# A change to a kernel

A Trainium2 kernel in raw Bass. Each change is traced through the code before it is run; then its result is given, and at the end why.

## The inputs

The reference program's inputs, by name, type and shape:

~~~text
L0_attn_hidden_states: float32 [8, 256, 256]
L0_attn_Wq: float32 [2048, 256]
L0_attn_Wk: float32 [2048, 256]
L0_attn_Wv: float32 [4096, 256]
L0_attn_Wo: float32 [256, 4096]
L0_attn_Wq_conv: float32 [2048, 128, 4]
L0_attn_bq_conv: float32 [2048]
L0_attn_Wk_conv: float32 [2048, 128, 4]
L0_attn_bk_conv: float32 [2048]
L0_attn_Wg: float32 [16, 256]
L0_attn_bg: float32 [16]
L0_attn_Wb: float32 [16, 256]
L0_attn_bb: float32 [16]
L0_ffn_gate_w: float32 [256, 7]
L0_ffn_expert_bias: float32 [7]
L0_ffn_shared_w1: float32 [1, 256, 256]
L0_ffn_shared_w2: float32 [1, 128, 256]
L0_ffn_routed_w1: float32 [7, 256, 256]
L0_ffn_routed_w2: float32 [7, 128, 256]
L1_attn_w_qkv: float32 [768, 256]
L1_attn_w_swiglu: float32 [2048, 256]
L1_attn_w_out: float32 [256, 1024]
L1_ffn_gate_w: float32 [8, 256]
L1_ffn_w1: float32 [8, 176, 256]
L1_ffn_w2: float32 [8, 176, 256]
L1_ffn_w3: float32 [8, 256, 176]
L1_ffn_sw1: float32 [352, 256]
L1_ffn_sw2: float32 [352, 256]
L1_ffn_sw3: float32 [256, 352]
L2_attn_wq: float32 [256, 256]
L2_attn_bq: float32 [256]
L2_attn_wk: float32 [256, 256]
L2_attn_bk: float32 [256]
L2_attn_wv: float32 [256, 256]
L2_attn_bv: float32 [256]
L2_attn_wo: float32 [256, 256]
L2_attn_bo: float32 [256]
L2_ffn_Wsh_up: float32 [2, 256, 128]
L2_ffn_Wsh_down: float32 [2, 128, 256]
L2_ffn_Wrt_up: float32 [16, 256, 128]
L2_ffn_Wrt_down: float32 [16, 128, 256]
L2_ffn_W_router: float32 [256, 16]
L3_attn_Wq: float32 [16, 256]
L3_attn_Wk: float32 [16, 256]
L3_attn_Wog: float32 [256, 256]
L3_attn_Wig: float32 [256, 256]
L3_attn_g_weight: float32 [256]
L3_ffn_W_router: float32 [8, 256]
L3_ffn_W_sgate: float32 [1, 256]
L3_ffn_Ws_gate_up: float32 [256, 1408]
L3_ffn_Ws_down: float32 [704, 256]
L3_ffn_We_gate_up: float32 [8, 256, 352]
L3_ffn_We_down: float32 [8, 176, 256]
~~~

## The kernel

This version passes the check below. Parts that the changes do not touch are left out, as marked.

~~~python
import concourse.bass as bass
from concourse import mybir
from contextlib import ExitStack
F32 = mybir.dt.float32
F32R = mybir.dt.float32r
BF16 = mybir.dt.bfloat16
I32 = mybir.dt.int32
F16 = mybir.dt.float16
ACT = mybir.ActivationFunctionType
ALU = mybir.AluOpType
AX = mybir.AxisListType
P = 128
B, S, D = 8, 256, 256
T = B * S
NT = T // P
KC = D // P
W = 512
NW = T // W
LN_EPS = 1e-5
L0_E, L0_F = 7, 128
L0_CAP = max(1, T // L0_E)
SHIFTS = (26, 22, 18, 14, 10, 6, 2, 0)
# ... lines 23 to 34 left out
PIECE = HEAD_COLS // PIECES
# ... lines 36 to 40 left out
NH, HD = 32, 8
# ... lines 42 to 45 left out
GK, GC = 16, 32
# ... lines 47 to 52 left out
        self.J, self.act, self.scale = J, act, scale
# ... lines 54 to 60 left out
        self.hid = F // self.HC
# ... lines 62 to 68 left out
        self.steps = NW * J
# ... lines 70 to 85 left out
        (self.pieces, self.steps, self.ln, self.tr, self.l0, self.moe, self.rt, self.added, self.blocks, self.xd, self.gates) = before
# ... lines 87 to 96 left out
EXPERTS = NW * L0_E
EARLY_UPS = 2 * len(SHIFTS) + NW
# ... lines 99 to 108 left out
def build(nc, d, out):
    with ExitStack() as ctx:
# ... lines 111 to 115 left out
        class Region:
            def __init__(self, lo, hi):
                self.hi, self.at = hi, lo
            def put(self, name, shape, dt=F32):
                t = nc.alloc_sbuf_tensor_at(name, shape, dt, offset=self.at)
                self.at += size_of(shape, dt)
                assert self.at <= self.hi, (name, self.at - self.hi)
                return t
        main = Region(-(-nc.sbuf_base // 64) * 64, nc.sbuf_usable_end)
        X = main.put('X', [P, NT, D])
        XTH = main.put('XTH', [P, KC, T], F32R)
        xtl = main.at
        XTL = main.put('XTL', [P, KC, T], F32R)
        RAW = main.put('RAW', [P, RAW_SLOTS, RAW_COLS])
        IDZ = main.put('IDZ', [P, S])
        TAB = main.put('TAB', [P, 2, P])
        ID, BLK, ONE = TAB[:, 0, :], TAB[0:112, 1, 0:112], TAB[0:112, 1, 112:113]
        ONE16 = main.put('ONE16', [P, 16])
        CSH = main.put('CSH', [112, len(SHIFTS)], I32)
        RWS = main.put('RWS', [P, 4, KC, 64], F32R)
        HALVES = main.put('HALVES', [32, 16])
        SEVEN = main.put('SEVEN', [P, 2 * NT], I32)
# ... lines 138 to 144 stand in the diff
        SD = main.put('SD', [P, 2 * NT])
        NB = main.put('NB', [P, NT])
        RS = main.put('RS', [P, 2 * NT])
        TRB = main.put('TRB', [P, 2, P], BF16)
        IOH = main.put('IOH', [P, P], F16)
        IDH = main.put('IDH', [P, NT], F16)
        M128 = main.put('M128', [P, NT])
        RST = main.put('RST', [P, 16, NT])
        W12 = main.put('W12', [P, 2, NT])
        SGT = main.put('SGT', [P, NT])
        POSI = main.put('POSI', [P, 2 * NT], I32)
        IDX = main.put('IDX', [P, NBP], I32)
        EBI = main.put('EBI', [1, NBP], I32)
        xn0 = main.at
        XN = main.put('XN', [P, NT, D])
        a0, a1 = main.at, nc.sbuf_usable_end
        r = Region(a0, a1)
        WH = r.put('WH', [P, FFNW], F32R)
        WL = r.put('WL', [P, FFNW], F32R)
        HID = r.put('HID', [P, L0_E, T])
        sc0 = r.at
        SC = r.put('SC', [112, T])
        sg0 = r.at
        SG = r.put('SG', [112, T], BF16)
# ... lines 169 to 171 left out
        SCW = Region(sg0, r.at).put('SCW', [P, NT, 112])
        CB = r.put('CB', [P, NT, 16])
        SM = r.put('SM', [P, 3, NT])
        LO, CAND, INC = (r.put(n, [112, 1], I32) for n in ('LO', 'CAND', 'INC'))
        CNT, FLG, NF = (r.put(n, [112, 1]) for n in ('CNT', 'FLG', 'NF'))
        LEAST = r.put('LEAST', [P, 8])
        LEFT = r.put('LEFT', [P, 8])
# ... lines 179 to 194 stand in the diff
        MCR = r.put('MCR', [P, 3 * P + 2 * NT + 16 * NT + 16])
        r = Region(xn0, a0)
        SGS = r.put('SGS', [P, 2, W])
        SHH = r.put('SHH', [P, 2, W], F32R)
# ... lines 199 to 201 left out
        MXG = Region(xn3, a0).put('MXG', [P, XGS, D])
        r = Region(a0, a1)
# ... lines 204 to 206 left out
        PRD = Region(r.at, a1).put('PRD', [P, 2, NT, 16])
# ... lines 208 to 213 left out
        r2 = Region(m0, a1)
# ... lines 215 to 329 left out
        r = Region(xtl, xtl + size_of([P, KC, T], F32R))
        GS2, SL, OB, GJ = (r.put(n, [P, 2, 2, D]) for n in ('GS2', 'SL', 'OB', 'GJ'))
        bank = [ctx.enter_context(nc.psum_tensor(f'bank{i}', [P, W], F32)) for i in range(8)]
        dgates = nc.dram_tensor('dgates', [2 * HK + 1, T], F32).ap()
        dxn = nc.dram_tensor('dxn', [T, D], F32).ap()
        dyo = nc.dram_tensor('dyo', [NBP * P, D], F32).ap()
        def sem(name):
            return ctx.enter_context(nc.semaphore(name))
# ... lines 338 to 341 left out
        w_ready = sem('w_ready')
        x_done = sem('x_done')
        dve_step = sem('dve_step')
# ... lines 345 to 352 stand in the diff
        xn_out, shared_added, half_added = sem('xn_out'), sem('shared_added'), sem('half_added')
        x_in = [sem(f'x_in{i}') for i in range(XGS)]
        y_out = [sem(f'y_out{i}') for i in range(3)]
# ... lines 356 to 359 left out
        up_done, act_done, prod_done, h_done = sem('up_done'), sem('act_done'), sem('prod_done'), sem('h_done')
        hh_done, h_ready, down_done = sem('hh_done'), sem('h_ready'), sem('down_done')
# ... lines 362 to 433 left out
        step = Steps()
        def f32(ap):
            return ap.bitcast(F32)
# ... lines 437 to 452 left out
        def front_moments(dve, st, g):
            tiles, part = tiles_of(g)
            if st.tailed:
                dve.wait_ge(x_done, st.xd - NT + GROUP * (g + 1))
# ... lines 457 to 462 left out
            nc.vector.tensor_scalar(VE[:, part], MV[:, part, 1], LN_EPS, None, ALU.add).then_inc(ln_var, 1)
# ... lines 464 to 466 left out
        def front_deviations(dve, st, g):
            part = tiles_of(g)[1]
            dve.wait_ge(ln_sd, GROUPS * st.ln + g + 1)
            step(nc.vector.reciprocal(RS[:, part], SD[:, part]))
            nc.vector.scalar_tensor_tensor(NB[:, part], MV[:, part, 0], -1.0, RS[:, part], ALU.mult, ALU.mult).then_inc(ln_rs, 1)
        def front_norm(act, st, g):
# ... lines 473 to 477 left out
            for t in tiles_of(g)[0]:
                nc.scalar.activation(rows_of(st, t), X[:, t, :], ACT.Identity, bias=NB[:, t:t + 1],
                                     scale=RS[:, t:t + 1]).then_inc(xn_ready, 1)
# ... lines 481 to 540 left out
        def pair_high(act, o, n, p):
            act.wait_ge(turned, n * HALF + p + 1)
            nc.scalar.activation(XTH[:, :, p * 2 * P:(p + 1) * 2 * P], o[:, :].rearrange('p (k t) -> p k t', k=KC),
                                 ACT.Copy).then_inc(xt_hi, 1)
        def pair_low(dve, o, n, p):
            dve.wait_ge(xt_hi, n * HALF + p + 1)
            part = slice(p * 2 * P, (p + 1) * 2 * P)
            nc.vector.tensor_tensor(XTL[:, :, part], o[:, :].rearrange('p (k t) -> p k t', k=KC), f32(XTH[:, :, part]),
                                    ALU.subtract).then_inc(xt_lo, 1)
# ... lines 550 to 561 left out
        def best_two(lo, hi, E):
            n = hi - lo
            le, rk, cb = LE[:, lo:hi, 0:E], RK[:, lo:hi, 0:E], CB[:, lo:hi, 0:E]
            most = SM[:, 2, lo:hi]
            wide = most.unsqueeze(2).to_broadcast([P, n, E])
            order = ORD[:, 0:E].unsqueeze(1).to_broadcast([P, n, E])
            for src, dst in ((le, rk), (cb, cb)):
                step(nc.vector.tensor_reduce(most, src, AX.X, ALU.max))
                step(nc.vector.tensor_tensor(dst, src, wide, ALU.is_ge))
                step(nc.vector.tensor_tensor(dst, dst, order, ALU.mult))
                step(nc.vector.tensor_reduce(most, dst, AX.X, ALU.max))
                step(nc.vector.tensor_tensor(dst, dst, wide, ALU.is_equal))
                if dst is rk:
                    step(nc.vector.scalar_tensor_tensor(cb, rk, -4.0, le, ALU.mult, ALU.add))
            step(nc.vector.tensor_tensor(rk, rk, cb, ALU.add))
# ... lines 577 to 583 stand in the diff
            last.then_inc(l0_turned, 1)
        def count0_tensor(pe, st, n):
            pe.wait_ge(flags, len(SHIFTS) * st.l0 + n + 1)
            nc.tensor.matmul(bank[4][0:112, 0:1], BLK, FLG[:, :], start=True, stop=True).then_inc(nflags, 1)
        def least0_tensor(pe, st):
            pe.wait_ge(l0_made, 6 * st.l0 + 4)
            nc.tensor.transpose(bank[5][:, 0:112], f32(LOW[:, :]), ID[0:112, 0:112]).then_inc(l0_turned, 1)
        def ranks0_tensor(pe, st):
            n = L0_E * NT
            pe.wait_ge(l0_made, 6 * st.l0 + 5)
# ... lines 594 to 620 stand in the diff
        def route0_vector(dve, st):
            dve.wait_ge(r_logits, HALF * (st.rt + 1))
            nc.vector.tensor_tensor(LG[:, :, 0:8], bank[4][:, 0:NT * 16].rearrange('p (t e) -> p t e', e=16)[:, :, 0:8],
                                    EB[:, :].unsqueeze(1).to_broadcast([P, NT, 8]), ALU.add).then_inc(l0_made, 1)
            dve.wait_ge(l0_sigmoid, st.l0 + 1)
            best_two(0, NT, L0_E)
            le, rk, cb = (t[:, :, 0:L0_E] for t in (LE, RK, CB))
            step(nc.vector.tensor_tensor(cb, le, rk, ALU.mult))
            step(nc.vector.tensor_scalar(rk, rk, 1.0, None, ALU.subtract))
            step(nc.vector.tensor_tensor(cb, cb, rk, ALU.add))
            for half in range(2):
                tiles = slice(8 * half, 8 * half + 8)
                nc.vector.tensor_copy(SCW[:, tiles, :].rearrange('p t (e r) -> p t e r', r=16),
# ... lines 634 to 640 stand in the diff
                                         accum_out=CNT[:, :]))
            nc.vector.tensor_scalar(FLG[:, :], CNT[:, :], float(L0_CAP), None, ALU.is_ge).then_inc(flags, 1)
        def search0_least(dve, st, n):
            dve.wait_ge(nflags, len(SHIFTS) * st.l0 + n + 1)
            step(nc.vector.tensor_scalar(NF[:, :], bank[4][0:112, 0:1], 1.0, 1.0, ALU.max, ALU.subtract))
            step(nc.vector.tensor_scalar(INC[:, :], NF[:, :], float(1 << SHIFTS[n]), None, ALU.mult))
# ... lines 647 to 667 stand in the diff
            step(nc.vector.tensor_tensor(flat(KEPT), flat(KEPT), total(1), ALU.subtract))
            step(nc.vector.tensor_tensor(flat(KEPT), flat(KEPT), total(2), ALU.add))
            product(EARLY_UPS + 1)
# ... lines 671 to 680 stand in the diff
            ff = st.f
            pe.wait_ge(w_ready, st.pieces + j + 1)
            for m in range(2):
                for k in range(KC):
# ... lines 685 to 687 left out
        def down_tensor(st, j, a, first, final, low=6):
            col = j * st.f.cols + st.f.cols - D
            for u in range(W // P):
                hid = slice(u * P, (u + 1) * P)
                last = mm3(bank[low + u // 2][:, (u % 2) * D:(u % 2 + 1) * D],
                           (HH[:, a, hid], HL[:, LOW_SLOT[a], hid]), (WH[:, col:col + D], WL[:, col:col + D]),
                           first and u % 2 == 0, final and u % 2 == 1)
            last.then_inc(down_done, 1)
        def round_tensor(pe, st, i):
            ff = st.f
            before = at(nc.tensor, i, ff.J, st.steps)
            for j in range(ff.J):
                up_tensor(pe, st, j, j % 2, at(nc.tensor, i, W, 0)).then_inc(up_done, 1)
                if j:
                    pe.wait_ge(h_ready, before + j)
# ... lines 703 to 705 left out
        def last_down(pe, st, count):
            pe.wait_ge(h_ready, count)
            down_tensor(st, st.f.J - 1, (st.f.J - 1) % 2, False, True)
        def round_scalar(act, st, i):
            ff = st.f
            before = at(nc.scalar, i, ff.J, st.steps)
            for j in range(ff.J):
                act.wait_ge(up_done, before + (j + 1))
                nc.scalar.activation(GS[:, j % 2, :], bank[j % 2][:, :], ff.act).then_inc(act_done, 1)
                if j >= 2:
                    act.wait_ge(down_done, before + (j - 1))
                act.wait_ge(h_done, before + (j + 1))
                nc.scalar.activation(HH[:, j % 2, :], HF[:, j % 2, :], ACT.Copy).then_inc(hh_done, 1)
        def round_vector(dve, st, i):
            ff = st.f
            before = at(nc.vector, i, ff.J, st.steps)
            for j in range(ff.J):
                a = j % 2
                dve.wait_ge(act_done, before + (j + 1))
                nc.vector.tensor_tensor(HF[:, a, :], GS[:, a, :], bank[2 + a][:, :], ALU.mult).then_inc(h_done, 1)
                if j == 0 and not isinstance(i, int):
                    dve.wait_ge(down_done, before)
                    add_result(st, nc.vector.snap(i * (W // P) - W // P)).then_inc(x_done, 1)
                if j >= 2:
                    dve.wait_ge(down_done, before + (j - 1))
                dve.wait_ge(hh_done, before + (j + 1))
                nc.vector.tensor_tensor(HL[:, LOW_SLOT[a], :], HF[:, a, :], f32(HH[:, a, :]), ALU.subtract).then_inc(h_ready, 1)
        def add_result(st, tile, low=6):
            for q in range(2):
                x = X[:, bass.ds(tile + 2 * q, 2), :]
                last = nc.vector.scalar_tensor_tensor(x, bank[low + q][:, :].rearrange('p (t d) -> p t d', t=2),
                                                      st.f.scale, x, ALU.mult, ALU.add)
            return last
        def rounds(eng, one_round, st):
            one_round(eng, st, 0)
            with eng.Fori(1, NW) as i:
                one_round(eng, st, i)
        def aft_tensor(pe, st):
            pe.wait_ge(xt_lo, st.tr * HALF)
            rounds(pe, round_tensor, st)
            last_down(pe, st, st.steps + NW * st.f.J)
        def aft_vector(dve, st):
            rounds(dve, round_vector, st)
# ... lines 749 to 755 stand in the diff
            front_tensor(pe, st)
            def up(s):
                w, j = (s, 0) if s < NW else expert_of(s - NW)
                if s >= 2:
                    pe.wait_ge(h_done, st.steps + s - 1)
                up_tensor(pe, st, j, s % 2, w * W).then_inc(up_done, 1)
            def shared_out(w):
                pe.wait_ge(h_ready, st.steps + w + 1)
# ... lines 764 to 787 stand in the diff
            up(2)
            scores0_tensor(pe, st, 1)
            up(3)
            for n in range(SEARCH):
                if n < NW:
                    shared_out(n)
                up(NW + 2 * n)
                up(NW + 2 * n + 1)
                count0_tensor(pe, st, n)
            up(EARLY_UPS)
            least0_tensor(pe, st)
# ... lines 799 to 815 stand in the diff
            route0_scalar(act, st)
            def silu(s):
                act.wait_ge(up_done, st.steps + s + 1)
                nc.scalar.activation(GS[:, s % 2, :], bank[s % 2][:, :], ACT.Silu).then_inc(act_done, 1)
            def shared_high(w):
                if w >= 2:
                    act.wait_ge(down_done, st.steps + w - 1)
                act.wait_ge(h_done, st.steps + w + 1)
                nc.scalar.activation(HH[:, w % 2, :], HF[:, w % 2, :], ACT.Copy).then_inc(hh_done, 1)
# ... lines 825 to 831 stand in the diff
            scores0_kept(act, st, 0, 0)
            shared_high(0)
            silu(2)
            scores0_kept(act, st, 1, 0)
            shared_high(1)
            silu(3)
            for n in range(SEARCH):
                if n < 2:
# ... lines 840 to 858 stand in the diff
            def product(s):
                w, j = (s, 0) if s < NW else expert_of(s - NW)
                o = HID[:, j - 1, w * W:(w + 1) * W] if j else HF[:, s % 2, :]
                dve.wait_ge(act_done, st.steps + s + 1)
                nc.vector.tensor_tensor(o, GS[:, s % 2, :], bank[2 + s % 2][:, :], ALU.mult).then_inc(h_done, 1)
            def shared_low(w):
                if w >= 2:
                    dve.wait_ge(down_done, st.steps + w - 1)
                dve.wait_ge(hh_done, st.steps + w + 1)
                nc.vector.tensor_tensor(HL[:, LOW_SLOT[w % 2], :], HF[:, w % 2, :], f32(HH[:, w % 2, :]), ALU.subtract).then_inc(h_ready, 1)
# ... lines 869 to 888 stand in the diff
            shared_low(0)
            scores0_kept(dve, st, 1, 1)
            shared_low(1)
            for n in range(SEARCH):
                if n:
                    product(NW - 1 + 2 * n)
                search0_flags(dve, st, n)
                if n == 0:
                    product(2)
                    product(3)
                product(NW + 2 * n)
# ... lines 900 to 903 left out
                search0_least(dve, st, n)
            product(EARLY_UPS - 1)
            keep0_flags(dve, st)
# ... lines 907 to 932 stand in the diff
        def slots_of(st, e_major, E):
            return bank[COUNT][:, e_major * 256:e_major * 256 + E * NT].rearrange('p (e t) -> p e t', t=NT)
        def moe_logits(pe, st, p):
# ... lines 936 to 949 left out
        def logits_high(act, st, p):
# ... lines 951 to 953 left out
            nc.scalar.activation(LGS[:, p % 2, :], bank[p % 2][0:32, 0:2 * P], ACT.Copy).then_inc(lg_sb, 1)
# ... lines 955 to 965 left out
        def shared_down(pe, st, s):
# ... lines 967 to 969 left out
            pe.wait_ge(h_ready, st.steps + s + 1)
            if j == 0 and st.added + w:
                pe.wait_ge(shared_added, st.added + w)
            for u in range(W // P):
                hid = slice(u * P, (u + 1) * P)
# ... lines 975 to 977 left out
            last.then_inc(down_done, 1)
# ... lines 979 to 991 left out
        def moe_tensor(pe, st):
# ... lines 993 to 1019 left out
            def up(b, col):
                n = st.blocks + b
                pe.wait_ge(b_xlo, n + 1)
                if b >= 2:
                    pe.wait_ge(b_hid, n - 1)
                for k in range(KC):
                    part = bass.ds(col + k * (m.piece if m.gated else P), F2)
                    x = slice(k * P, (k + 1) * P)
                    last = mm3(bank[UP_BANK[b % 2]][:, 0:F2], (GH[:, b % DEEP, x], GL[:, b % DEEP, x]), (MWH[:, part], MWL[:, part]),
                               k == 0, k == KC - 1)
                last.then_inc(b_up, 1)
# ... lines 1031 to 1039 left out
            def down(b, col):
# ... lines 1041 to 1044 left out
                for c in range(m.HC):
                    part = bass.ds(col + c * m.piece + (F2 if m.gated else KC * P), D)
# ... lines 1047 to 1087 left out
        def shared_scalar(act, st, s):
            a = s % 2
            act.wait_ge(up_done, st.steps + s + 1)
            nc.scalar.activation(SGS[:, a, :], bank[a][:, :], st.m.act).then_inc(act_done, 1)
            if st.m.gated:
                act.wait_ge(h_done, st.gates + s + 1)
            else:
                act.wait_ge(act_done, st.steps + s + 1)
            nc.scalar.activation(SHH[:, a, :], SGS[:, a, :], ACT.Copy).then_inc(hh_done, 1)
# ... lines 1097 to 1100 left out
        def pieces_high(act, st, lo, hi):
            for j in range(lo, hi):
# ... lines 1103 to 1105 left out
                nc.scalar.activation(MWH[:, at_:at_ + cols], RAW[:, n % RAW_SLOTS, 0:cols], ACT.Copy).then_inc(w_hi, 1)
        def moe_scalar(act, st):
# ... lines 1108 to 1113 left out
            if m.E + 1 == 9 and st.name == 'L3':
                nc.scalar.activation(SGT[:, :].unsqueeze(2), bank[LOGIT][:, 0:256].rearrange('p (t e) -> p t e', e=16)[:, :, 8:9], ACT.Sigmoid).then_inc(sg_done, 1)
                act.wait_ge(sg_done, st.moe - 3)
# ... lines 1117 to 1123 left out
            def high(b):
                act.wait_ge(b_turned, st.blocks + b + 1)
                nc.scalar.activation(GH[:, b % DEEP, :], bank[X_BANK[b % 2]][:, 0:D], ACT.Copy).then_inc(b_xhi, 1)
# ... lines 1127 to 1133 left out
            def hidden_high(b):
                n = st.blocks + b
                act.wait_ge(b_hturned, n + 1)
                nc.scalar.activation(HTH[0:m.hid, b % DEEP, 0:m.HC, :],
                                     bank[TURNED_BANK[b % 2]][0:m.hid, 0:m.HC * P].rearrange('p (c t) -> p c t', t=P),
                                     ACT.Copy).then_inc(b_hhi, 1)
# ... lines 1140 to 1146 left out
            if not m.gated:
                nc.scalar.sem_inc(b_act, m.blocks)
# ... lines 1149 to 1178 left out
        def moe_shift(dve, st):
# ... lines 1180 to 1183 left out
            nc.vector.tensor_tensor(ML1[:, :, 0:E], lg, MS[:, 0, :].unsqueeze(2).to_broadcast([P, NT, E]), ALU.subtract).then_inc(routed, 1)
# ... lines 1185 to 1222 left out
        def moe_hot(dve, st, c):
# ... lines 1224 to 1232 left out
            nc.vector.tensor_tensor(BHOT[:, c % 2, :, :], LOH[:, cols].unsqueeze(2).to_broadcast([P, CHUNK, P]),
                                    IOH[:, :].unsqueeze(1).to_broadcast([P, CHUNK, P]), ALU.is_equal).then_inc(r_hot, 1)
# ... lines 1235 to 1246 left out
        def shared_vector(dve, st, s):
            a = s % 2
            dve.wait_ge(act_done, st.steps + s + 1)
            if st.m.gated:
                nc.vector.tensor_tensor(SGS[:, a, :], SGS[:, a, :], bank[2 + a][:, :], ALU.mult).then_inc(h_done, 1)
            dve.wait_ge(hh_done, st.steps + s + 1)
            nc.vector.tensor_tensor(SHL[:, a, :], SGS[:, a, :], f32(SHH[:, a, :]), ALU.subtract).then_inc(h_ready, 1)
        def shared_add(dve, st, w):
            dve.wait_ge(down_done, st.steps + st.m.J * (w + 1))
# ... lines 1256 to 1266 left out
        def combine(dve, st, t):
            n = NT * st.moe + t
            x = X[:, t, :]
            if t % (W // P) == 0:
                dve.wait_ge(shared_added, st.added + t // (W // P) + 1)
# ... lines 1272 to 1278 left out
            last.then_inc(x_done, 1)
        def moe_vector(dve, st):
# ... lines 1281 to 1305 left out
            def low(b):
                n = st.blocks + b
                dve.wait_ge(b_xhi, n + 1)
                nc.vector.tensor_tensor(GL[:, b % DEEP, :], bank[X_BANK[b % 2]][:, 0:D], f32(GH[:, b % DEEP, :]),
                                        ALU.subtract).then_inc(b_xlo, 1)
            def product(b):
                dve.wait_ge(b_act, st.blocks + b + 1)
                nc.vector.tensor_tensor(HB[:, b % DEEP, 0:m.F], HB[:, b % DEEP, 0:m.F], bank[UP_BANK[b % 2]][:, m.F:2 * m.F], ALU.mult).then_inc(b_hid, 1)
            def hidden_low(b):
                dve.wait_ge(b_hhi, st.blocks + b + 1)
                nc.vector.tensor_tensor(HTL[0:m.hid, b % DEEP, 0:m.HC, :],
                                        bank[TURNED_BANK[b % 2]][0:m.hid, 0:m.HC * P].rearrange('p (c t) -> p c t', t=P),
                                        f32(HTH[0:m.hid, b % DEEP, 0:m.HC, :]), ALU.subtract).then_inc(b_hlo, 1)
# ... lines 1319 to 1353 left out
        def moe_pool(pool, st):
            m = st.m
            for j in range(m.pieces):
# ... lines 1357 to 1362 left out
                nc.gpsimd.tensor_tensor(MWL[:, at_:at_ + cols], RAW[:, n % RAW_SLOTS, 0:cols], f32(MWH[:, at_:at_ + cols]),
                                        ALU.subtract).then_inc(w_ready, 1)
# ... lines 1365 to 1375 left out
            for t in range(NT):
                if t >= YGS // 2:
                    pool.wait_ge(x_done, st.xd + t - YGS // 2 + 1)
# ... lines 1379 to 1590 left out
        def attn0_pool(pool, st):
            def piece_lo(parity, slot, split):
                part = slice(slot * PIECE, (slot + 1) * PIECE)
# ... lines 1594 to 1665 left out
        def attn1_scalar(act, st):
# ... lines 1667 to 1684 left out
            for t in range(NT):
                if t >= 4:
                    act.wait_ge(aft_pool, NT + 2 * (t - 4) + 2)
                nc.scalar.activation(WF[:, t % 4, D:2 * D], QKS[:, t, D:2 * D], ACT.Exp,
                                     scale=RS[:, 2 * t + 1:2 * t + 2]).then_inc(aft_act, 1)
# ... lines 1690 to 1745 left out
        def attn2_tensor(pe, st):
# ... lines 1747 to 1794 left out
            def batch(b, prev=True, new=True, following=True):
# ... lines 1796 to 1833 left out
                def output(t):
# ... lines 1835 to 1838 left out
                    for _ in range(1):
                        for c in range(KC):
                            part = slice(t * P, (t + 1) * P)
# ... lines 1842 to 1886 left out
        def attn2_scalar(act, st):
            def high(b, c):
# ... lines 1889 to 1896 left out
            def rows(b, g):
                act.wait_ge(rows_done, at(nc.scalar, b, NG, g + 1))
                nc.scalar.activation(QKX[:, g, :, :], bank[0][:, :].rearrange('p (m t) -> p m t', m=2), ACT.Copy).then_inc(rows_sb, 1)
            def result(c, count):
                act.wait_ge(o_norm, count)
                nc.scalar.activation(OTH[:, c, :], ON[:, c, :], ACT.Copy).then_inc(o_hi, 1)
# ... lines 1903 to 1939 left out
        def attn2_vector(dve, st):
            def low(b, c):
                dve.wait_ge(qk_high, at(nc.vector, b, 4, 2 + 2 * c))
                for m in range(2):
                    nc.vector.scalar_tensor_tensor(QKL[:, m, c, :], bank[1][:, m * S:(m + 1) * S], ABIAS[:, m, c:c + 1],
                                                   f32(QKH[:, m, c, :]), ALU.add, ALU.subtract).then_inc(qk_low, 1)
# ... lines 1946 to 1958 left out
            def batch(b, prev=True, new=True, following=True):
                n0 = at(nc.vector, b, NH, 0)
                def mask(h):
                    for n, part in enumerate((slice(0, P), slice(P, TRI))):
                        last = nc.vector.tensor_tensor_reduce(out=SX[:, h % RING2, part], in0=bank[4 + h % 2][:, part], in1=FMASK[:, part],
                                                              scale=-float(HD) ** -0.5, scalar=3e38, op0=ALU.add, op1=ALU.min,
# ... lines 1965 to 1971 left out
                for u in range(NH // 2 if new else 8):
# ... lines 1973 to 1982 left out
                    for n in (2 * u, 2 * u + 1):
# ... lines 1984 to 1989 left out
                        if prev and n == 15:
                            dve.wait_ge(o_done, at(nc.vector, b, 1, 0))
                            dve.wait_ge(x_done, at(nc.vector, b, 1, st.xd - 1))
                            nc.vector.tensor_tensor(YO[:, :, :], bank[1][:, :].rearrange('p (t d) -> p t d', t=2),
                                                    BO[:, :].unsqueeze(1).to_broadcast([P, 2, D]), ALU.add).then_inc(o_bias, 1)
# ... lines 1995 to 2013 left out
        def attn2_sync(sp, st):
            for t, name in ((ABIAS, 'abias'), (FMASK, 'fmask'), (REPR, 'rep')):
                sp.dma_start(t[tuple([slice(None)] * len(t.shape))], d[name]).then_inc(ld_c, 16)
            sp.dma_start(BO[:, :], d['bo'].to_broadcast([P, D])).then_inc(ld_c, 16)
        SCORE_BANKS = (4, 5, 6, 7, 0, 1)
        def attn2_pool(pool, st):
# ... lines 2020 to 2029 left out
            def spread_sums(c, count):
                heads = slice(c * HPC, (c + 1) * HPC)
                pool.wait_ge(o_rd, count)
                nc.gpsimd.tensor_tensor(RDX[:, :, c * P:(c + 1) * P].rearrange('p t (h d) -> p t h d', d=HD),
                                        RD[:, :, heads].unsqueeze(3).to_broadcast([P, 2, HPC, HD]),
                                        ONE16[:, 0:HD].unsqueeze(1).unsqueeze(1).to_broadcast([P, 2, HPC, HD]), ALU.mult).then_inc(sums_wide, 1)
            def result_low(c, count):
                pool.wait_ge(o_hi, count)
                nc.gpsimd.tensor_tensor(OTL[:, c, :], ON[:, c, :], f32(OTH[:, c, :]), ALU.subtract).then_inc(o_lo, 1)
            def batch(b, prev=True, new=True):
# ... lines 2040 to 2045 left out
                if prev:
# ... lines 2047 to 2049 left out
                    nc.gpsimd.tensor_tensor(x, x, YO[:, :, :], ALU.add).then_inc(x_done, 1)
# ... lines 2051 to 2059 left out
        def attn3_tensor(pe, st):
# ... lines 2061 to 2089 left out
            with pe.Fori(0, B // 2) as i:
# ... lines 2091 to 2103 left out
                for a in range(2):
                    pe.wait_ge(go_lo, two + (a + 1))
                    pe.wait_ge(gg_sum, two + (a + 1))
                    for t in range(2):
                        for c in range(KC):
                            part = slice(t * P, (t + 1) * P)
# ... lines 2110 to 2112 left out
        def attn3_scalar(act, st):
            for n in range(POOL_PIECES, 10):
                slot = st.pieces + n
                act.wait_ge(raw_in[slot % RAW_SLOTS], 16 * (slot // RAW_SLOTS + 1))
                nc.scalar.activation(GWH[:, n, :], RAW[:, slot % RAW_SLOTS, 0:512], ACT.Copy).then_inc(gw_hi, 1)
# ... lines 2118 to 2120 left out
            nc.scalar.activation(GA[:, :], GKS[:, :], ACT.Sigmoid, scale=-1.0).then_inc(ga_sb, 1)
            nc.scalar.activation(GQ[:, :], bank[0][:, 0:S], ACT.Silu).then_inc(gq_sb, 1)
            for n in range(HALF):
                act.wait_ge(xg_done, n + 1)
                nc.scalar.activation(XG[:, 2 * n:2 * n + 2, :], bank[2 + n % 2][:, :].rearrange('p (t d) -> p t d', t=2),
                                     ACT.Copy).then_inc(xg_kept, 1)
            with act.Fori(0, B // 2) as i:
                two = nc.scalar.snap(i * 2)
                for a in range(2):
                    act.wait_ge(os_done, two + (a + 1))
                    act.wait_ge(go_done, two + (a + 1))
                    nc.scalar.activation(OB[:, a, :, :], bank[a][:, :].rearrange('p (t d) -> p t d', t=2), ACT.Copy).then_inc(go_kept, 1)
                for a in range(2):
                    act.wait_ge(go_turned, two + (a + 1))
                    nc.scalar.activation(GTH[:, a, :, :], bank[2 + a][:, :].rearrange('p (c t) -> p c t', c=KC), ACT.Copy).then_inc(go_hi, 1)
# ... lines 2136 to 2145 left out
        def attn3_vector(dve, st):
            dve.wait_ge(w_ready, st.pieces + POOL_PIECES)
            for n in range(POOL_PIECES, 10):
                dve.wait_ge(gw_hi, n - POOL_PIECES + 1)
                nc.vector.tensor_tensor(GWL[:, n, :], RAW[:, (st.pieces + n) % RAW_SLOTS, 0:512], f32(GWH[:, n, :]),
                                        ALU.subtract).then_inc(w_ready, 1)
            nc.vector.sem_inc(w_hi, 10 - POOL_PIECES)
            nc.vector.sem_inc(gg_sum, 2)
            nc.vector.sem_inc(os_done, 2)
            step(nc.vector.memset(KCH[:, :, :], 0.0))
            dve.wait_ge(ga_sb, 1)
            for c in range(NGC):
                part = slice(c * GC, (c + 1) * GC)
# ... lines 2159 to 2172 left out
            nc.vector.sem_inc(kch_ready, 1)
            for r, o in enumerate(SCORE_BANKS):
                dve.wait_ge(gs_done, r + 1)
                nc.vector.tensor_tensor(ATA[:, 2 * r:2 * r + 2, :, :], bank[o][:, :].rearrange('p (n b t) -> p n b t', n=2, b=B),
                                        TMASK[:, 2 * r * GC:2 * (r + 1) * GC].rearrange('p (n t) -> p n t', n=2).unsqueeze(2)
                                        .to_broadcast([P, 2, B, GC]), ALU.mult).then_inc(gs_masked, 1)
            dve.wait_ge(gs_masked, len(SCORE_BANKS))
            with dve.Fori(0, B // 2) as i:
# ... lines 2181 to 2184 left out
                for a in range(2):
                    dve.wait_ge(go_hi, two + (a + 1))
                    nc.vector.tensor_tensor(GTL[:, a, :, :], bank[2 + a][:, :].rearrange('p (c t) -> p c t', c=KC), f32(GTH[:, a, :, :]),
                                            ALU.subtract).then_inc(go_lo, 1)
# ... lines 2189 to 2202 left out
            nc.vector.sem_inc(mean_sq, 1)
            dve.wait_ge(root, 3)
            step(nc.vector.reciprocal(RS[:, 0:NT], SD[:, 0:NT]))
            for t in range(NT):
                nc.vector.scalar_tensor_tensor(X[:, t, :], OS[:, t, :], RS[:, t:t + 1], X[:, t, :], ALU.mult, ALU.add).then_inc(x_done, 1)
        def attn3_sync(sp, st):
            sp.dma_start(GMASK[:, :], d['gmask']).then_inc(ld_c, 16)
            sp.dma_start(TMASK[:, :], d['tmask']).then_inc(ld_c, 16)
            sp.dma_start(GG[:, :], d['gg'].to_broadcast([P, D])).then_inc(ld_c, 16)
# ... lines 2212 to 2219 left out
        def _(sp):
            sp.dma_start(X[:, :, :], d['x'].rearrange('(t p) d -> p t d', p=P)).then_inc(ld_x, 16)
# ... lines 2222 to 2225 left out
            sp.dma_start(EB[:, :], d['ebias'].to_broadcast([P, 8])).then_inc(ld_c, 16)
            sp.dma_start(ORD[:, :], d['order'].to_broadcast([P, 16])).then_inc(ld_c, 16)
            sp.dma_start(MCR[:, :], d['moec']).then_inc(ld_c, 16)
            for st in stages:
# ... lines 2230 to 2233 left out
                if st.kind.startswith('attn') and st.xd:
                    sp.wait_ge(x_done, st.xd)
# ... lines 2236 to 2246 left out
            for g in range(GROUPS):
                sp.wait_ge(x_done, xd - NT + GROUP * (g + 1))
                sp.dma_start(out[g * W:(g + 1) * W, :].rearrange('(t p) d -> p t d', p=P), X[:, tiles_of(g)[1], :]).then_inc(st_out, 16)
            sp.wait_ge(st_out, 16 * GROUPS)
        def split_pieces(pool, st, count, cols, hi, lo):
            for j in range(count):
# ... lines 2253 to 2257 left out
                nc.gpsimd.tensor_tensor(lo(j), slot, f32(hi(j)), ALU.subtract).then_inc(w_ready, 1)
        @block.gpsimd
        def _(pool):
            for st in stages:
                if st.xd:
                    pool.wait_ge(x_done, st.xd)
# ... lines 2264 to 2272 left out
                    split_pieces(pool, st, POOL_PIECES, 512, lambda j: GWH[:, j, :], lambda j: GWL[:, j, :])
                if st.name == 'AFT':
                    pool.wait_ge(aft_rows, 2 * NT + NT)
                if st.kind == 'ffn':
# ... lines 2277 to 2282 stand in the diff
            for st in stages:
                if st.name == 'L0':
                    l0_tensor(pe, st)
                if st.name == 'AFT':
# ... lines 2287 to 2319 left out
        def _(dve):
            dve.wait_ge(ld_c, 112)
            nc.vector.tensor_copy(TRB[:, :, :], MCR[:, 0:2 * P].rearrange('p (n m) -> p n m', n=2)).then_inc(consts, 1)
            nc.vector.tensor_copy(IOH[:, :], MCR[:, 2 * P:3 * P]).then_inc(consts, 1)
            nc.vector.tensor_copy(IDH[:, :], MCR[:, 3 * P:3 * P + NT])
            nc.vector.tensor_copy(M128[:, :], MCR[:, 3 * P + NT:3 * P + 2 * NT])
# ... lines 2326 to 2332 stand in the diff
                nc.vector.memset(SIZES[:, 2 * m.router + 1:2 * m.router + 2], float(m.base))
            nc.vector.memset(RWS[:, :, :, 48:64].bitcast(F32), 0.0)
            nc.vector.tensor_copy(RWS[:, :, :, 0:16], RWR[:, :, :, :]).then_inc(consts, 1)
            dve.wait_ge(consts, 3)
            nc.vector.tensor_copy(RWS[:, :, :, 32:48], RWR[:, :, :, :])
            nc.vector.tensor_tensor(RWS[:, :, :, 16:32], RWR[:, :, :, :], f32(RWS[:, :, :, 0:16]), ALU.subtract).then_inc(consts, 1)
            dve.wait_ge(ld_x, 16)
            for st in stages:
                if st.xd:
                    dve.wait_ge(x_done, st.xd)
                if st.name == 'L0':
# ... lines 2344 to 2454 left out
~~~

## The check

Each version is built for the chip and then run in the instruction-level simulator with its race detector on. The run must end, and the outputs must be finite and agree with the reference within bounds. A version can fail by a data race, a semaphore race, a deadlock, NaN or inf, wrong values, a read of memory that it has not written, or a refusal by the build. The simulator fills memory that was never written with NaN and refuses most reads of bytes that still belong to an earlier tile. The race detector takes semaphore waits and drains, with what follows from them, as order. Queue order serves between TensorE's matmuls and transposes, except in the row-tile case below; on another engine it does not order a compute instruction's write after an earlier compute instruction's read, whatever the distance. It also counts as data races, when nothing orders them, two engines on one PSUM bank and 32-partition quadrant, reads included; two matmuls from different row tiles of one tiling mode into one bank and quadrant; and two Pool instructions in which different Q7 cores both read or both write the same 16 partitions, the cores being counted from each operand's start partition. A wait on an engine's compute instruction covers its earlier compute instructions. Most reads of SBUF or PSUM bytes last written under another tensor's name are refused, padding included.

## Change 1, to the kernel above

~~~diff
--- before.py
+++ after.py
@@ -138,7 +138,6 @@
         SIZES = main.put('SIZES', [P, 8])
         EB = main.put('EB', [P, 8])
         ORD = main.put('ORD', [P, 16])
-        HALR = main.put('HALR', [32, 16], F32R)
         ST6 = main.put('ST6', [P, NT, 6])
         MV = main.put('MV', [P, NT, 2])
         VE = main.put('VE', [P, 2 * NT])
@@ -179,16 +178,13 @@
         EQ = r.put('EQ', [P, 2, L0_E, NT], BF16)
         LOW = r.put('LOW', [112, P], I32)
         r = Region(sc0, a1)
-        CT = r.put('CT', [32, T], F32R)
         KEPT = r.put('KEPT', [P, L0_E, NT])
         KW = r.put('KW', [P, L0_E, NT])
-        CTI = r.put('CTI', [P, NT, 32], F32R)
-        HOTS = r.put('HOTS', [32, L0_E, P], F32R)
         r = Region(xn0, a0)
         GS = r.put('GS', [P, 2, W])
         HH = r.put('HH', [P, 3, W], F32R)
         HL = r.put('HL', [P, 3, W], F32R)
-        HF = Region(xn0 + 8 * W * 4 // 2, a0).put('HF', [P, 2, W])
+        HF = Region(xn0 + 4 * W * 4, a0).put('HF', [P, 2, W])
         LOW_SLOT = (1, 2, 0)
         r = Region(xn0, a0)
         RWR = r.put('RWR', [P, 4, KC, 16])
@@ -345,8 +341,8 @@
         ln_var, ln_sd, ln_rs = sem('ln_var'), sem('ln_sd'), sem('ln_rs')
         xn_ready, turned, xt_hi, xt_lo = sem('xn_ready'), sem('turned'), sem('xt_hi'), sem('xt_lo')
         logits, lg_sb = sem('logits'), sem('lg_sb')
-        l0_made, l0_sigmoid, l0_turned, l0_copied, comb_on, sg_done = (sem(n) for n in (
-            'l0_made', 'l0_sigmoid', 'l0_turned', 'l0_copied', 'comb_on', 'sg_done'))
+        l0_made, l0_sigmoid, l0_turned, l0_copied, sg_done = (sem(n) for n in (
+            'l0_made', 'l0_sigmoid', 'l0_turned', 'l0_copied', 'sg_done'))
         shared_done = sem('shared_done')
         r_logits, routed, r_exp, r_prefix, r_hot, r_hot_read = (sem(n) for n in (
             'r_logits', 'routed', 'r_exp', 'r_prefix', 'r_hot', 'r_hot_read'))
@@ -577,7 +573,7 @@
         def scores0_tensor(pe, st, half):
             pe.wait_ge(l0_made, 6 * st.l0 + 2 + half)
             if half:
-                pe.wait_ge(l0_copied, 8 * st.l0 + 2)
+                pe.wait_ge(l0_copied, 4 * st.l0 + 2)
             for t in range(8):
                 last = nc.tensor.transpose(bank[4 + t // 4][0:112, (t % 4) * P:(t % 4 + 1) * P],
                                            SCW[:, 8 * half + t, :], ID)
@@ -594,27 +590,13 @@
             nc.tensor.matmul(bank[5][:, 2 * n:3 * n], TRB[:, 0, :], EQ[:, 1, :, :].rearrange('p e t -> p (e t)'), start=True, stop=True)
             nc.tensor.matmul(bank[5][:, 0:2 * n], TRB[:, 1, :], EQ[:, :, :, :].rearrange('p c e t -> p (c e t)'),
                              start=True, stop=True).then_inc(l0_turned, 1)
-        def kept0_tensor(pe, st, half):
-            pe.wait_ge(l0_made, 6 * st.l0 + 6)
-            if half:
-                pe.wait_ge(l0_copied, 8 * st.l0 + 6)
-            for t in range(8):
-                last = nc.tensor.transpose(bank[4 + t // 4][0:32, (t % 4) * P:(t % 4 + 1) * P], f32(CTI[:, 8 * half + t, :]), ID)
-            last.then_inc(l0_turned, 1)
         def scores0_kept(eng, st, half, q):
-            eng.wait_ge(l0_turned, 6 * st.l0 + half + 1)
+            eng.wait_ge(l0_turned, 4 * st.l0 + half + 1)
             part = SC[:, (2 * half + q) * W:(2 * half + q + 1) * W]
             if q == 0:
                 nc.scalar.activation(part, bank[4][0:112, :], ACT.Copy).then_inc(l0_copied, 1)
             else:
                 nc.vector.tensor_copy(part, bank[5][0:112, :]).then_inc(l0_copied, 1)
-        def kept0_kept(eng, st, half, q):
-            eng.wait_ge(l0_turned, 6 * st.l0 + 4 + half + 1)
-            part = CT[:, (2 * half + q) * W:(2 * half + q + 1) * W]
-            if q == 0:
-                nc.scalar.activation(part, bank[4][0:32, :], ACT.Copy).then_inc(l0_copied, 1)
-            else:
-                nc.vector.tensor_copy(part, bank[5][0:32, :]).then_inc(l0_copied, 1)
         def route0_scalar(act, st):
             act.wait_ge(l0_made, 6 * st.l0 + 1)
             nc.scalar.activation(LE[:, :, 0:8], LG[:, :, 0:8], ACT.Sigmoid).then_inc(l0_sigmoid, 1)
@@ -634,7 +616,7 @@
                                       CB[:, tiles, 0:L0_E].unsqueeze(3).to_broadcast([P, 8, L0_E, 16])).then_inc(l0_made, 1)
         def search0_flags(dve, st, n):
             if n == 0:
-                dve.wait_ge(l0_copied, 8 * st.l0 + 4)
+                dve.wait_ge(l0_copied, 4 * st.l0 + 4)
                 step(nc.vector.memset(LO[:, :], 0))
             step(nc.vector.tensor_tensor(CAND[:, :], LO[:, :], CSH[:, n:n + 1], ALU.bitwise_or))
             step(nc.vector.tensor_scalar(SG[:, :], SC[:, :], f32(CAND[:, :]), None, ALU.is_ge, ALU.add,
@@ -647,21 +629,19 @@
             step(nc.vector.tensor_tensor(LO[:, :], LO[:, :], INC[:, :], ALU.bitwise_or))
             if n == len(SHIFTS) - 1:
                 nc.vector.tensor_copy(LOW[:, :], LO[:, :].to_broadcast([112, P])).then_inc(l0_made, 1)
-                step(nc.vector.tensor_copy(HOTS[:, :, :], HALR[:, 0:L0_E].unsqueeze(2).to_broadcast([32, L0_E, P])))
         def keep0_flags(dve, st):
             score = CB[:, :, 0:L0_E].rearrange('p t e -> p e t')
             least = LEAST[:, 0:L0_E].unsqueeze(2).to_broadcast([P, L0_E, NT])
-            dve.wait_ge(l0_turned, 6 * st.l0 + 3)
+            dve.wait_ge(l0_turned, 4 * st.l0 + 3)
             step(nc.vector.tensor_copy(LEAST[:, 0:L0_E].unsqueeze(2), bank[5][:, 0:112].rearrange('p (e r) -> p e r', r=16)[:, :, 0:1]))
             nc.vector.tensor_tensor(EQ[:, 0, :, :], score, least, ALU.is_gt)
-            step(nc.vector.memset(CTI[:, :, :].bitcast(F32), 0.0))
             nc.vector.tensor_tensor(EQ[:, 1, :, :], score, least, ALU.is_equal).then_inc(l0_made, 1)
         def keep0_weights(dve, st, product):
             n = L0_E * NT
             total = lambda c: bank[5][:, c * n:(c + 1) * n]
             by_e = lambda ap: ap.rearrange('p (e t) -> p e t', t=NT)
             flat = lambda t: t[:, :, :].rearrange('p e t -> p (e t)')
-            dve.wait_ge(l0_turned, 6 * st.l0 + 4)
+            dve.wait_ge(l0_turned, 4 * st.l0 + 4)
             step(nc.vector.tensor_reduce(LEFT[:, 0:L0_E], by_e(total(0)), AX.X, ALU.add))
             step(nc.vector.tensor_scalar(LEFT[:, 0:L0_E], LEFT[:, 0:L0_E], -1.0, float(L0_CAP), ALU.mult, ALU.add))
             step(nc.vector.tensor_tensor_scan(flat(KEPT), RST[:, 0:L0_E, :].rearrange('p e t -> p (e t)'), total(1), 0.0, ALU.mult, ALU.add))
@@ -671,10 +651,8 @@
             step(nc.vector.tensor_tensor(KEPT[:, :, :], LEFT[:, 0:L0_E].unsqueeze(2).to_broadcast([P, L0_E, NT]), KEPT[:, :, :], ALU.is_gt))
             step(nc.vector.tensor_tensor(KEPT[:, :, :], KEPT[:, :, :], EQ[:, 1, :, :], ALU.mult))
             step(nc.vector.tensor_tensor(KEPT[:, :, :], KEPT[:, :, :], EQ[:, 0, :, :], ALU.add))
-            step(nc.vector.tensor_tensor(KW[:, :, :], KEPT[:, :, :], CB[:, :, 0:L0_E].rearrange('p t e -> p e t'), ALU.mult))
-            high = CTI[:, :, 0:L0_E].rearrange('p t e -> p e t')
-            step(nc.vector.tensor_copy(high, KW[:, :, :]))
-            nc.vector.tensor_tensor(CTI[:, :, 16:16 + L0_E].rearrange('p t e -> p e t'), KW[:, :, :], f32(high), ALU.subtract).then_inc(l0_made, 1)
+            nc.vector.scalar_tensor_tensor(KW[:, :, :], KEPT[:, :, :], st.f.scale, CB[:, :, 0:L0_E].rearrange('p t e -> p e t'),
+                                           ALU.mult, ALU.mult).then_inc(l0_made, 1)
         def at(eng, b, scale, plus):
             return b * scale + plus if isinstance(b, int) else eng.snap(b * scale + plus)
         def up_tensor(pe, st, j, a, tok):
@@ -749,7 +727,7 @@
             dve.wait_ge(down_done, st.steps + NW * st.f.J)
             add_result(st, T // P - W // P).then_inc(x_done, 1)
         SEARCH = len(SHIFTS)
-        WINDOW_BANKS = (6, 0, 6, 2)
+        PAIR_BANKS = (6, 4)
         def expert_of(x):
             return x // L0_E, 1 + x % L0_E
         def l0_tensor(pe, st):
@@ -764,24 +742,16 @@
                 if w:
                     pe.wait_ge(shared_done, NW * st.l0 + w)
                 down_tensor(st, 0, w % 2, True, True)
-            def comb(i):
-                w, j = expert_of(i)
-                if i == 0:
-                    pe.wait_ge(l0_copied, 8 * (st.l0 + 1))
-                if i >= 2:
-                    pe.wait_ge(prod_done, EXPERTS * st.l0 + i - 1)
-                nc.tensor.matmul(bank[4 + i % 2][:, :], HOTS[:, j - 1, :], CT[:, w * W:(w + 1) * W],
-                                 start=True, stop=True).then_inc(comb_on, 1)
             def down(i):
                 w, j = expert_of(i)
                 if i == 0:
                     pe.wait_ge(shared_done, NW * (st.l0 + 1))
-                elif j == 1 and w >= 2 and WINDOW_BANKS[w] == WINDOW_BANKS[w - 2]:
-                    pe.wait_ge(x_done, st.xd + w - 1)
-                elif j == 1:
-                    pe.wait_ge(h_done, st.steps + NW + EXPERTS)
+                if i == 1:
+                    pe.wait_ge(l0_made, 6 * (st.l0 + 1))
+                if i >= 2:
+                    pe.wait_ge(prod_done, EXPERTS * st.l0 + i - 1)
                 pe.wait_ge(h_ready, st.steps + NW + i + 1)
-                down_tensor(st, j, i % 3, j == 1, j == L0_E, WINDOW_BANKS[w])
+                down_tensor(st, j, i % 3, True, True, PAIR_BANKS[i % 2])
             up(0)
             up(1)
             scores0_tensor(pe, st, 0)
@@ -799,17 +769,9 @@
             up(EARLY_UPS + 1)
             ranks0_tensor(pe, st)
             up(EARLY_UPS + 2)
-            kept0_tensor(pe, st, 0)
-            up(EARLY_UPS + 3)
-            kept0_tensor(pe, st, 1)
-            up(EARLY_UPS + 4)
-            for i in range(3):
-                comb(i)
             for i in range(EXPERTS):
-                if i + 3 < EXPERTS:
-                    comb(i + 3)
-                if EARLY_UPS + 5 + i < NW + EXPERTS:
-                    up(EARLY_UPS + 5 + i)
+                if EARLY_UPS + 3 + i < NW + EXPERTS:
+                    up(EARLY_UPS + 3 + i)
                 down(i)
         def l0_scalar(act, st):
             front_scalar(act, st)
@@ -825,7 +787,7 @@
             def high(i):
                 w, j = expert_of(i)
                 act.wait_ge(down_done, st.steps + NW + max(i - 2, 0))
-                act.wait_ge(prod_done, EXPERTS * st.l0 + i + 1)
+                act.wait_ge(h_done, st.steps + NW + i + 1)
                 nc.scalar.activation(HH[:, i % 3, :], HID[:, j - 1, w * W:(w + 1) * W], ACT.Copy).then_inc(hh_done, 1)
             silu(0)
             silu(1)
@@ -840,19 +802,24 @@
                     shared_high(n + 2)
                 silu(NW + 2 * n)
                 silu(NW + 2 * n + 1)
-            for s in range(EARLY_UPS, EARLY_UPS + 3):
-                silu(s)
-            kept0_kept(act, st, 0, 0)
-            silu(EARLY_UPS + 3)
-            kept0_kept(act, st, 1, 0)
-            silu(EARLY_UPS + 4)
+            silu(EARLY_UPS)
+            silu(EARLY_UPS + 1)
             high(0)
             high(1)
+            silu(EARLY_UPS + 2)
             for i in range(EXPERTS):
                 if i + 2 < EXPERTS:
                     high(i + 2)
-                if EARLY_UPS + 5 + i < NW + EXPERTS:
-                    silu(EARLY_UPS + 5 + i)
+                if EARLY_UPS + 3 + i < NW + EXPERTS:
+                    silu(EARLY_UPS + 3 + i)
+        def l0_pool(pool, st):
+            for i in range(EXPERTS):
+                w, j = expert_of(i)
+                pool.wait_ge(h_ready, st.steps + NW + i)
+                pool.wait_ge(down_done, st.steps + NW + max(i - 2, 0))
+                pool.wait_ge(hh_done, st.steps + NW + i + 1)
+                nc.gpsimd.tensor_tensor(HL[:, LOW_SLOT[i % 3], :], HID[:, j - 1, w * W:(w + 1) * W], f32(HH[:, i % 3, :]),
+                                        ALU.subtract).then_inc(h_ready, 1)
         def l0_vector(dve, st):
             front_vector(dve, st)
             route0_vector(dve, st)
@@ -869,20 +836,17 @@
             def shared_in(w):
                 dve.wait_ge(down_done, st.steps + w + 1)
                 add_result(st, w * (W // P)).then_inc(shared_done, 1)
-            def weighted(i):
+            def added(i):
                 w, j = expert_of(i)
-                dve.wait_ge(comb_on, EXPERTS * st.l0 + i + 1)
-                hid = HID[:, j - 1, w * W:(w + 1) * W]
-                nc.vector.tensor_tensor(hid, hid, bank[4 + i % 2][:, :], ALU.mult).then_inc(prod_done, 1)
-            def low(i):
-                w, j = expert_of(i)
-                dve.wait_ge(down_done, st.steps + NW + max(i - 2, 0))
-                dve.wait_ge(hh_done, st.steps + NW + i + 1)
-                nc.vector.tensor_tensor(HL[:, LOW_SLOT[i % 3], :], HID[:, j - 1, w * W:(w + 1) * W], f32(HH[:, i % 3, :]),
-                                        ALU.subtract).then_inc(h_ready, 1)
-            def window_in(w):
-                dve.wait_ge(down_done, st.steps + NW + L0_E * (w + 1))
-                add_result(st, w * (W // P), WINDOW_BANKS[w]).then_inc(x_done, 1)
+                dve.wait_ge(down_done, st.steps + NW + i + 1)
+                for u in range(W // P):
+                    t = w * (W // P) + u
+                    last = nc.vector.scalar_tensor_tensor(X[:, t, :], bank[PAIR_BANKS[i % 2] + u // 2][:, (u % 2) * D:(u % 2 + 1) * D],
+                                                          KW[:, j - 1, t:t + 1], X[:, t, :], ALU.mult, ALU.add)
+                last.then_inc(prod_done, 1)
+                dve.wait_ge(prod_done, EXPERTS * st.l0 + i + 1)
+                if j == L0_E:
+                    nc.vector.sem_inc(x_done, 1)
             product(0)
             product(1)
             scores0_kept(dve, st, 0, 1)
@@ -907,26 +871,11 @@
             product(EARLY_UPS)
             keep0_weights(dve, st, product)
             product(EARLY_UPS + 2)
-            kept0_kept(dve, st, 0, 1)
-            product(EARLY_UPS + 3)
-            kept0_kept(dve, st, 1, 1)
             dve.wait_ge(shared_done, NW * (st.l0 + 1))
-            weighted(0)
-            weighted(1)
-            product(EARLY_UPS + 4)
-            weighted(2)
-            low(0)
-            low(1)
             for i in range(EXPERTS):
-                if i + 3 < EXPERTS:
-                    weighted(i + 3)
-                if i + 2 < EXPERTS:
-                    low(i + 2)
-                if EARLY_UPS + 5 + i < NW + EXPERTS:
-                    product(EARLY_UPS + 5 + i)
-                if i and i % L0_E == 0:
-                    window_in(i // L0_E - 1)
-            window_in(NW - 1)
+                added(i)
+                if EARLY_UPS + 3 + i < NW + EXPERTS:
+                    product(EARLY_UPS + 3 + i)
         LOGIT, COUNT = 4, 5
         INDEX_COL = 256
         X_BANK, UP_BANK, TURNED_BANK, DOWN_BANK = (2, 4), (0, 1), (3, 6), (5, 7)
@@ -2277,6 +2226,8 @@
                     cols = st.f.cols
                     split_pieces(pool, st, st.f.J, cols, lambda j: WH[:, j * cols:(j + 1) * cols],
                                  lambda j: WL[:, j * cols:(j + 1) * cols])
+                if st.name == 'L0':
+                    l0_pool(pool, st)
         @block.tensor
         def _(pe):
             pe.wait_ge(ld_c, 112)
@@ -2326,7 +2277,6 @@
             nc.vector.tensor_copy(RST[:, :, :].rearrange('p e t -> p (e t)'), MCR[:, 3 * P + 2 * NT:3 * P + 2 * NT + 16 * NT])
             nc.vector.memset(ONE16[:, :], 1.0)
             nc.vector.tensor_copy(HALVES[:, :], MCR[0:32, 3 * P + 2 * NT + 16 * NT:])
-            nc.vector.tensor_copy(HALR[:, :], MCR[0:32, 3 * P + 2 * NT + 16 * NT:])
             nc.vector.memset(SEVEN[:, :], 7)
             for m in MOES.values():
                 nc.vector.memset(SIZES[:, 2 * m.router:2 * m.router + 1], float(m.ecols))
~~~

### Trace

1. The hunks, in order.
 - The first drops `HALR` (64 bytes per partition of main).
 - The second drops `CT`, `CTI` and `HOTS`, so `KEPT` and `KW` move to `sc0`; the offset of `HF` is rewritten.
 - The third drops the semaphore `comb_on`.
 - The fourth and fifth rebase `l0_copied` to 4 and `l0_turned` to 4 per layer, and remove `kept0_tensor` and `kept0_kept`.
 - The search and keep hunks drop the `HOTS` copy, the `CTI` memset and the `CTI` writes. `KW` becomes one `scalar_tensor_tensor` with `st.f.scale`, incrementing `l0_made`.
 - `WINDOW_BANKS` becomes `PAIR_BANKS = (6, 4)`. `comb` goes, and `down(i)` gets new waits.
 - On ACT, `high` waits on `h_done`, and the tail order changes.
 - A new `l0_pool` makes `HL` and increments `h_ready`.
 - On DVE, `weighted`, `low` and `window_in` give way to `added(i)`, which reads PSUM and `KW` and updates `X`.
 - `l0_pool` is called; the `HALR` copy goes.

2. Layout. The old `HF` offset is 8*512*4//2 = 8192 and the new one is 4*512*4 = 8192, so nothing moves. `GS` covers 0 to 4096, `HH` 4096 to 10240, `HL` 10240 to 16384, and `HF` 8192 to 12288, which is `HH` slot 2 and `HL` slot 0. `KEPT` and `KW` take 448 bytes each at `sc0`, on top of `SC`. The last read of `SC` is the stepped `tensor_scalar` in `search0_flags(7)`, and the scan that first writes `KEPT` follows on the same engine after that wait. Space only shrinks. This closes.

3. Counts. `l0_made`: LG 1, SCW 2 and 3, LOW 4, EQ 5, KW 6, matching the factor 6. `l0_turned`: two score halves, least, ranks, making 4; the waits at +1, +2, +3 and +4 agree. `l0_copied`: four score copies, and the wait at +4 agrees. With EXPERTS = 28 and EARLY_UPS = 20, the ups and products run from s = 0 to 31. DVE issues them as 0, 1, 2, 3, 4, 5, ..., 19, 20, 21 (inside `keep0_weights`), 22, then 23+i. So `h_done` = steps+n+1 means product n is done, and `high(i)` waiting for steps+NW+i+1 names product(4+i), the right one.

4. Does the slot reuse in `HH` and `HL` hold? `high(3)` waits `down_done` steps+NW+1, so down(0) has finished with slot 0. Down(0) itself waited for `h_ready` steps+NW+1, so Pool's read of `HH` slot 0 is over too. `high(2)` writes the bytes of `HF` slot 0; `down_done` steps+NW means shared down 3 ran, which needed `h_ready` 4 and therefore every shared low. Pool(2) writes `HL[LOW_SLOT[2]]` = slot 0 = `HF` slot 1 under the same wait. The last trip, i = 27, waits NW+25, so down(24) is done. Closed.

5. Is `h_ready` a semaphore race with two incrementing engines? Pool(i) first waits `h_ready` at steps+NW+i. Pool(0) thus starts after the four DVE increments, and each later trip after its own predecessor. The values are unambiguous. Pool reads SBUF only, all operands start at partition 0, and the F32R output matches the weight split already done on Pool. Closed.

6. Banks. Down(i) writes banks 6 and 7 for even i, 4 and 5 for odd i. Down(0) waits `shared_done` 4, after the last shared add's reads of banks 6 and 7. Down(1) waits `l0_made` 6, so the DVE reads of `total(...)` in bank 5 and the search reads in bank 4 are complete. For i = 2, `prod_done` 1 means added(0) has left banks 6 and 7; for i = 27, 26 means added(25) has left 4 and 5. In each bank the start flag falls on the first half, and the second half finds cleared bits; the Trainium skill's PSUM page gives overwrite there. Closed.

7. Can the new order lock up? In trip 0, PE issues up(23), which needs product(21), then down(0), which needs Pool(0), which needs `high(0)`, which needs product(4) and the shared downs. DVE waits in added(0) for down(0), then does product(23). PE trip 1 has up(24), needing product(22), issued before added(0). Trip 2 has up(25), needing product(23), after added(0), and down(0) was issued two trips earlier. ACT trip i needs down(i-1) for `high(i+2)` and up(23+i) for `silu`; both precede. The ups stop at i = 8. No cycle.

8. Values. `KW` is KEPT*scale*CB, per token and per expert. Down is linear, so weighting after it is equivalent. `added` uses `KW[:, j - 1, t:t + 1]` with t = 4w+u, matching the 128-token piece of PSUM. One PSUM input, one SBUF tensor and an fp32 pointer scalar are legal. `X` is re-read by added(i+1) after `dve.wait_ge(prod_done, ... i + 1)`, and `x_done` still rises four times. Closed.

9. Who orders the write of `KW` before its first read? The write is `nc.vector.scalar_tensor_tensor(KW...).then_inc(l0_made, 1)`: no `step`, and DVE does not wait on `l0_made` afterwards. Next on DVE come product(22), the `shared_done` wait, and added(0), whose `last` instructions read `KW[:, 0, 0:1]` to `KW[:, 0, 3:4]`.

10. Each intervening wait is tested for an indirect path.
 - Product(22) waits `act_done` 23, from silu(22), from up(22), which waited `h_done` steps+21, that is product(20), before `keep0_weights`.
 - `shared_done` comes from `shared_in`. Its calls are left out, but the printed lines from `keep0_flags` on contain none, so all precede `KW`.
 - Added(0) waits `down_done` steps+NW+1. Down(0) takes the branch `if i == 0: pe.wait_ge(shared_done, ...)`; the `l0_made` wait sits under `if i == 1`. Its `h_ready` comes from Pool(0), behind `high(0)` and product(4).
 - Earlier on PE, up(23) waits `h_done` steps+22, product(21). That product is issued by `product(EARLY_UPS + 1)`, before the `is_gt`, the two further `KEPT` steps and the `KW` write. Ranks waited `l0_made` 5.
 None reaches the `KW` instruction.

11. Does queue order suffice? The Trainium skill's VectorE page says the per-instruction drain does not make a same-engine read-after-write safe, and shows stale per-partition scalar operands. It adds that one intervening DVE operation removed the stale read on silicon, and product(22) is such an operation. The detector, however, takes semaphore waits and explicit drains as order, and neither stands here. From added(1) the path exists: down(1) waited for `l0_made` 6. Only added(0) is exposed.

12. Weighing. Layout, counts, slots, banks, progress and arithmetic close. The remaining fault is the pair `KW` write and added(0) read on DVE, unordered on every schedule because the missing edge is in the code. The values would probably still be right, so the forecast is that the race detector reports a data race on `KW` first.

Verdict before the run: it fails with a data race (chance of passing: 20 in 100).

### Result

The version failed with a data race.

~~~text
RaceCondition: Single-core race (core 0)
READ(KW_102) without proper synchronization with prior op WRITE(KW_102) which is DVE instruction #186, but this READ is only synchronized with DVE instructions through #185.
Prior Instruction I-31835 : DVE TensorScalarPtr wait:S[dve_step]>=77 out=[dt.float32@KW_102_set:[[112, 128], [1, 112]]] in=[dt.float32@KEPT_101_set:[[112, 128], [1, 112]], 0.5, dt.float32@CB_89_set:[[256, 128], [1, 7], [16, 16]]] op0=AluOpType.mult reverse0=False op1=AluOpType.mult reverse1=False apply_transpose=False is_tensor_scalar_addr=False is_scalar_tensor_tensor=True is_tensor_tensor_scan=False negate_second_output=False  update:S[l0_made]++1
Current Instruction I-31840 : DVE TensorScalarPtr wait:S[down_done]>=5 out=[dt.float32@X_49_set:[[4096, 128], [1, 256]]] in=[dt.float32@bank6_set:[[512, 128], [1, 256]], dt.float32@KW_102_set:[[112, 128], [1, 1]], dt.float32@X_49_set:[[4096, 128], [1, 256]]] op0=AluOpType.mult reverse0=False op1=AluOpType.add reverse1=False apply_transpose=False is_tensor_scalar_addr=False is_scalar_tensor_tensor=True is_tensor_tensor_scan=False negate_second_output=False 
~~~

## Trying a fix

Steps 9 to 11 found this fault. I-31835, DVE #186, writes `KW_102` and increments `l0_made`; I-31840, in added(0), waits only `down_done` 5 and is synchronized through #185. The repair tried here makes DVE wait for the sixth `l0_made` increment before added(0).

~~~diff
--- before.py
+++ after.py
@@ -873,4 +873,5 @@
             product(EARLY_UPS + 2)
             dve.wait_ge(shared_done, NW * (st.l0 + 1))
+            dve.wait_ge(l0_made, 6 * (st.l0 + 1))
             for i in range(EXPERTS):
                 added(i)
~~~

The count 6 * (st.l0 + 1) is reached only when the `KW` write completes, so every later `added` read is ordered. All six increments precede the wait on DVE, so it adds no cycle and changes no count. The traced slots, banks and `X` updates look ordered. The remaining risk is a second fault that the first race hid, perhaps in left-out lines that meet the new Pool work or `KW`. Chance of passing: 85 in 100.

The patched version passed the check.

The pass confirms that the wait orders the `KW` write before added(0) and that no second fault showed in the simulator; the patched version was not run on a chip. It cures the fault. The wait stands after product(22) and the `shared_done` wait, so it gives up no part of the change, only the freedom of added(0) to start before `KW` is complete. Moving PE's `l0_made` wait to down(0) would also give the edge, untested.

## Why change 1 failed

The deciding rule is the check's: waits and drains give order on VectorE, queue position does not. The skill's VectorE page agrees that the engine's own per-instruction drain does not make a same-engine read-after-write safe. Before the change, `step` around the `KW` write supplied the wait.

On a chip (not run), the page measured that one intervening DVE operation removes the stale scalar read, and product(22) intervenes; the page gives no guarantee for it.

The trace in hindsight. Steps 9 and 10 decided it and hold: the unstepped `KW` write, then each wait between it and added(0) followed back to an event before that write. Step 11 rightly limits the exposure to added(0), since down(1) waits for the sixth `l0_made`.

The pass of the patched version, which adds only one wait, shows that in the simulator the slots, banks, counts and progress of steps 2 to 8 hold no second fault that the check reports. Step 10 used left-out `shared_in` calls, but the printed lines after `keep0_flags` bound them. Step 12's remark that the values would probably be right without the wait is a guess; the failing run stopped at the race.

To carry over. When an edit turns a stepped write on VectorE into one that only increments another semaphore, find what orders the first later access to those bytes on the same engine: a wait on that increment or on a later VectorE compute instruction, a chain of waits through other engines that starts from one of them, or a drain. Check the first loop trip separately, because its branch may skip the wait that covers the others.
